# A change to a kernel

A Trainium2 kernel in raw Bass for eight cores. Each change is traced through the code before it is run; then its result is given, and at the end why.

## The inputs

From the reference program:

~~~python
kernel_name = 'mk_sandwich_d1_jaxref_1024_8283ee'
def setup_inputs(seed: int = 0):
    np.random.seed(seed)
    _w = jnp.asarray
    def _L0_attn_setup():
        import jax, jax.numpy as jnp
        import numpy as np
        D_MODEL = 1024
        N_HEADS = 16
        HEAD_DIM = 64
        WINDOW = 512
        ROPE_BASE = 10000.0
        def _rope_tables(L, hd, dtype):
            inv_freq = 1.0 / ROPE_BASE ** (jnp.arange(0, hd, 2, dtype=jnp.float32) / hd)
            freqs = jnp.arange(L, dtype=jnp.float32)[:, None] * inv_freq[None, :]
            cos = jnp.repeat(jnp.cos(freqs), 2, axis=-1).astype(dtype)
            sin = jnp.repeat(jnp.sin(freqs), 2, axis=-1).astype(dtype)
            return (cos, sin)
        def _rotate_half(x):
            x1 = x[..., ::2]
            x2 = x[..., 1::2]
            return jnp.stack((-x2, x1), axis=-1).reshape(x.shape)
        key = jax.random.key(seed)
        k1, k2, k3 = jax.random.split(key, 3)
        x = jax.random.normal(k1, (1, 4096, D_MODEL), jnp.float32)
        w_qkv = jax.random.normal(k2, (D_MODEL, 3 * D_MODEL), jnp.float32) * 0.02
        w_out = jax.random.normal(k3, (D_MODEL, D_MODEL), jnp.float32) * 0.02
        return {'x': x, 'w_qkv': w_qkv, 'w_out': w_out}
    _L0_attn_in = _L0_attn_setup()
    def _L0_ffn_setup():
        import jax, jax.numpy as jnp
        import numpy as np
        DIM = 1024
        def _reference_tuple_inner(x, W_r, W_k, W_v, mu_r, mu_k):
            B, T, C = x.shape
            x_prev = jnp.concatenate([jnp.zeros((B, 1, C), x.dtype), x[:, :-1, :]], axis=1)
            xr = mu_r * x + (1.0 - mu_r) * x_prev
            xk = mu_k * x + (1.0 - mu_k) * x_prev
            r = jax.nn.sigmoid(jnp.einsum('btc,dc->btd', xr, W_r))
            k = jnp.einsum('btc,dc->btd', xk, W_k)
            k_act = jnp.square(jax.nn.relu(k))
            out = r * jnp.einsum('btc,dc->btd', k_act, W_v)
            new_state = x[:, -1, :]
            return (out, new_state)
        key = jax.random.key(seed)
        ks = jax.random.split(key, 6)
        B, T, C = (8, 2048, DIM)
        x = jax.random.normal(ks[0], (B, T, C), dtype=jnp.float32)
        s = 1.0 / np.sqrt(C)
        W_r = jax.random.uniform(ks[1], (C, C), jnp.float32, -s, s)
        W_k = jax.random.uniform(ks[2], (C, C), jnp.float32, -s, s)
        W_v = jax.random.uniform(ks[3], (C, C), jnp.float32, -s, s)
        mu_r = jax.random.uniform(ks[4], (C,), jnp.float32)
        mu_k = jax.random.uniform(ks[5], (C,), jnp.float32)
        return {'x': x, 'W_r': W_r, 'W_k': W_k, 'W_v': W_v, 'mu_r': mu_r, 'mu_k': mu_k}
    _L0_ffn_in = _L0_ffn_setup()
    _d = {
        "L0_attn_x": _L0_attn_in["x"],
        "L0_attn_w_qkv": _L0_attn_in["w_qkv"],
        "L0_attn_w_out": _L0_attn_in["w_out"],
        "L0_ffn_W_r": _L0_ffn_in["W_r"],
        "L0_ffn_W_k": _L0_ffn_in["W_k"],
        "L0_ffn_W_v": _L0_ffn_in["W_v"],
        "L0_ffn_mu_r": _L0_ffn_in["mu_r"],
        "L0_ffn_mu_k": _L0_ffn_in["mu_k"],
    }
    _x0 = _d["L0_attn_x"]
    _d["L0_attn_x"] = jax.random.normal(jax.random.fold_in(jax.random.key(seed), 1), (4, 4096, 1024), dtype=_x0.dtype)
    del _x0
    return _d
~~~

## The kernel

This version passes the check below. Parts that the changes do not touch are left out, as marked.

~~~python
import numpy as np
import ml_dtypes
import concourse.bass as bass
import concourse.mybir as mybir
from concourse.bass_utils import run_bass_kernel_spmd
from contextlib import ExitStack
F32 = mybir.dt.float32
BF16 = mybir.dt.bfloat16
AF = mybir.ActivationFunctionType
ALU = mybir.AluOpType
AX = mybir.AxisListType
bfloat16 = ml_dtypes.bfloat16
D = 1024
NH = 16
HD = 64
EXT = 2560
NT = 20
QT0 = 3
NQ = NT - QT0
OUT_T = 2048
MASKV = -1e30
EPS = 1e-5
R = 8
RP = 6
SEMS = (
    "setup", "masks", "krows", "consts_on", "wk", "wv", "wq", "wo", "wff",
    "xA", "xB", "tabA", "tabB", "resA", "resB", "spA", "spB",
    "mv1", "rstd1", "xln", "mm", "emptyA", "emptyB", "nat",
    "sc", "mx", "nm", "rowE", "rowO", "st", "ex", "msk", "av", "oev",
    "mv2", "rstd2", "nb2", "t1n", "x2",
    "ld0", "ld1", "ld2", "ld3", "ld4", "ld5", "ld6", "ld7", "mv3", "rstd3", "xl2", "x2T", "mix", "mm2", "relu", "kact", "sg1", "sg2", "sig",
    "ff", "mv4", "rstd4", "nb4", "t2", "ob",
    "store0", "store1", "store2", "store3", "store4", "store5", "store6", "store7",
)
MM_SLOT = {"x": -2, "k0": 1, "k1": 3, "q0": 5, "kt": 6, "q1": 7, "m": 28, "v0": 9, "qt": 10, "v1": 11,
           "ot": 56, "w0": 57, "w1": 59}
STEP_SLOT = {"xload": -32, "tabload": -25, "stats1": -11, "rstd1": -10, "norm1": -7,
             "kodd": 7, "qodd": 11,
             "resload": 40, "stats2a": 58, "stats2b": 60, "rstd2": 61, "nb2": 62, "apply2": 63, "add2": 64, "spill": 65}
KV_SLOT = {"x": -2, "k0": 0, "k1": 1, "v0": 2, "v1": 3, "kt": 5, "kodd": 5,
           "xload": -24, "tabload": -23, "stats1": -6, "rstd1": -5, "norm1": -4}
ST_OFF = 31
AV_LAG = 3
N_FIRST = -30
N_LAST = 20 * (NT - 1) + 66
def slot_table():
    table = {}
    for t in range(NT):
        if t < QT0:
            for what, off in KV_SLOT.items():
                table[(what, 60 - 10 * (QT0 - t) + off)] = t
        else:
            for what, off in {**MM_SLOT, **STEP_SLOT}.items():
                table[(what, 20 * t + off)] = t
            for p in range(8):
                table[("s%d" % p, 20 * t + 12 + 2 * p)] = t
    return table
AT = slot_table()
def tile_at(n, what):
    return AT.get((what, n))
def mm_units():
    order = []
    for n in range(N_FIRST, N_LAST):
        for kind in MM_SLOT:
            t = tile_at(n, kind)
            if t is not None:
                order.append((kind, t))
    return {u: i for i, u in enumerate(order)}
MMI = mm_units()
def mm_no(kind, t):
    return MMI[(kind, t)] + 1
def pair_no(t, p):
    return (t - QT0) * 8 + p
def unit_at(n, lag):
    t, u = divmod(n - ST_OFF - lag, 20)
    g, kb = divmod(u, 5)
    if not QT0 <= t < NT or (t == QT0 and kb == 0):
        return None
    return t, g, kb
def unit_no(t, g, kb):
    if t == QT0:
        return g * 4 + kb - 1
    return 16 + (t - QT0 - 1) * 20 + g * 5 + kb
def mask_no(t, g, kb):
    if t == QT0:
        return g
    return 4 + (t - QT0 - 1) * 8 + g * 2 + (1 if kb == 4 else 0)
def group_no(t, g):
    return (t - QT0) * 4 + g
def rope_no(t, i):
    if t < QT0:
        return 2 * t + i
    return 6 + 4 * (t - QT0) + i
def build_nc():
    nc = bass.Bass("TRN2", target_bir_lowering=False)
    d_x = nc.dram_tensor("x_ext", [EXT, D], F32, kind="ExternalInput").ap()
    d_wqkv = nc.dram_tensor("wqkv", [D, 3 * D], F32, kind="ExternalInput").ap()
    d_wout = nc.dram_tensor("wout", [D, D], F32, kind="ExternalInput").ap()
    d_wr = nc.dram_tensor("wr", [D, D], F32, kind="ExternalInput").ap()
    d_wk = nc.dram_tensor("wk", [D, D], F32, kind="ExternalInput").ap()
    d_wv = nc.dram_tensor("wv", [D, D], F32, kind="ExternalInput").ap()
    d_tabs = nc.dram_tensor("tabs", [128, EXT], F32, kind="ExternalInput").ap()
    d_mus = nc.dram_tensor("mus", [128, 16], F32, kind="ExternalInput").ap()
    d_consts = nc.dram_tensor("consts", [128, 8], F32, kind="ExternalInput").ap()
    d_ident = nc.dram_tensor("ident", [128, 128], BF16, kind="ExternalInput").ap()
    d_mq = nc.dram_tensor("mq", [128, 5 * 640], BF16, kind="ExternalInput").ap()
    d_krows = nc.dram_tensor("krows", [64, 1024], BF16, kind="ExternalInput").ap()
    d_out = nc.dram_tensor("out", [OUT_T, D], F32, kind="ExternalOutput").ap()
    d_spill = nc.dram_tensor("x2spill", [NQ * 128, D], F32, kind="Internal").ap()
    es = ExitStack()
    S = {n: es.enter_context(nc.semaphore(n)) for n in SEMS}
# ... lines 112 to 118 left out
    with es:
        consts = es.enter_context(nc.sbuf_tensor("sb_consts", [128, 8], F32))
        mus = es.enter_context(nc.sbuf_tensor("sb_mus", [128, 16], F32))
        ident = es.enter_context(nc.sbuf_tensor("sb_ident", [128, 128], BF16))
        wbig = es.enter_context(nc.sbuf_tensor("wbig", [128, 24 * 1024], BF16))
        CE = consts[:, 2:3]
        CH = consts[:, 3:4]
        CHALO = consts[:, 5:6]
        def wslice(base, c, lo, n):
            return wbig[:, base * 8192 + c * 1024 + lo:base * 8192 + c * 1024 + lo + n]
        with ExitStack() as p1:
            def sb(name, shape, dt):
                return p1.enter_context(nc.sbuf_tensor(name, shape, dt))
# ... lines 132 to 139 left out
            xln = sb("xln", [128, 2048], BF16)
            xlt = sb("xlt", [128, 2048], BF16)
# ... lines 142 to 146 left out
            onat = sb("onat", [128, 1024], BF16)
            oTs = sb("oTs", [128, 1024], BF16)
# ... lines 149 to 158 left out
            PS = p1.enter_context(nc.psum_tensor("PS", [128, 4096], F32))
            PSf = PS.ap()
            PSb = PS.ap().bitcast(BF16)
            def mm_col(kind, t):
                return 3072 + (MMI[(kind, t)] % 2) * 512
            def empty_sem(kind, t):
                return S["emptyA"] if MMI[(kind, t)] % 2 == 0 else S["emptyB"]
            def empty_cnt(kind, t):
                return MMI[(kind, t)] // 2 + 1
            def wait_bank(pe, kind, t):
                i = MMI[(kind, t)]
                if i >= 2:
                    pe.wait_ge(S["emptyA"] if i % 2 == 0 else S["emptyB"], i // 2)
            def xsem(t):
                return S["xA"] if t % 2 == 0 else S["xB"]
            def tabsem(t):
                return S["tabA"] if t % 2 == 0 else S["tabB"]
            def ressem(t):
                return S["resA"] if t % 2 == 0 else S["resB"]
            def spsem(t):
                return S["spA"] if t % 2 == 0 else S["spB"]
            def odd_even_cnt(t, first):
                return 16 * ((t - first) // 2 + 1)
            def x_tile(t):
                return xb[:, (t % 2) * 1024:(t % 2) * 1024 + 1024]
            def x2_tile(t):
                return x2s[:, (t % 2) * 1024:(t % 2) * 1024 + 1024]
            def stat(tab, t, k, n):
                return tab[:, (t % 2) * 16 + k:(t % 2) * 16 + k + n]
# ... lines 188 to 200 left out
            def sync_p1(sync):
                for n in range(N_FIRST, N_LAST):
                    t = tile_at(n, "xload")
                    if t is not None:
                        if t >= 2:
                            sync.wait_ge(S["xln"], t - 1)
                        sync.dma_start(out=x_tile(t), in_=d_x[t * 128:(t + 1) * 128, :]).then_inc(xsem(t), 16)
                    if t == 0:
                        for dst, src in ((consts, d_consts), (mus, d_mus), (ident, d_ident)):
                            sync.dma_start(out=dst[:], in_=src).then_inc(S["setup"], 16)
                    if n == 30:
                        sync.wait_ge(S["wv"], 64)
                        sync.dma_start(out=bass.AP(kE, 64 * 8192, [[8192, 64], [1024, 8], [1, 1024]]),
                                       in_=bass.AP(d_krows.tensor, 0, [[1024, 64], [0, 8], [1, 1024]])).then_inc(S["krows"], 16)
                        sync.dma_start(out=bass.AP(kO, 0, [[8192, 64], [1024, 8], [1, 1024]]),
                                       in_=bass.AP(d_krows.tensor, 0, [[1024, 64], [0, 8], [1, 1024]])).then_inc(S["krows"], 16)
                        sync.dma_start(out=mqs[:], in_=d_mq).then_inc(S["masks"], 16)
                    t = tile_at(n, "tabload")
                    if t is not None:
                        if t >= 2:
                            done = "k1" if t - 2 < QT0 else "q1"
                            sync.wait_ge(empty_sem(done, t - 2), empty_cnt(done, t - 2))
                        sync.dma_start(out=tabs[:, (t % 2) * 128:(t % 2) * 128 + 128],
                                       in_=d_tabs[:, t * 128:(t + 1) * 128]).then_inc(tabsem(t), 16)
                    t = tile_at(n, "resload")
                    if t is not None:
                        if t >= QT0 + 2:
                            sync.wait_ge(spsem(t - 2), odd_even_cnt(t - 2, QT0))
                        sync.dma_start(out=x2_tile(t), in_=d_x[t * 128:(t + 1) * 128, :]).then_inc(ressem(t), 16)
                    t = tile_at(n, "m")
                    if t is not None:
                        par = (t % 2) * 1024
                        sync.wait_ge(empty_sem("m", t), empty_cnt("m", t))
                        sync.dma_start(out=bass.AP(qE, 64 * 2048 + par, [[2048, 1], [128, 8], [1, 128]]),
                                       in_=mT[64:72, :]).then_inc(S["rowE"], 16)
                        sync.dma_start(out=bass.AP(qO, par, [[2048, 1], [128, 8], [1, 128]]),
                                       in_=mT[0:8, :]).then_inc(S["rowO"], 16)
                    t = tile_at(n, "spill")
                    if t is not None:
                        sync.wait_ge(S["x2"], t - QT0 + 1)
                        sync.dma_start(out=d_spill[(t - 3) * 128:(t - 2) * 128, :], in_=x2_tile(t)).then_inc(spsem(t), 16)
            def transposes(pe, kind, t, src, base):
                col = 2 * mm_col(kind, t)
                for c in range(8):
                    last = pe.transpose(PSb[:, col + c * 128:col + (c + 1) * 128],
                                        src[:, base + c * 128:base + (c + 1) * 128], ident[:])
                last.then_inc(S["mm"], 1)
            def product(pe, kind, t, lhs, lbase, base, lo):
                col = mm_col(kind, t)
                for c in range(8):
                    last = pe.matmul(PSf[:, col:col + 512], lhs[:, lbase + c * 128:lbase + (c + 1) * 128],
                                     wslice(base, c, lo, 512), start=(c == 0), stop=(c == 7))
                last.then_inc(S["mm"], 1)
            def tensor_p1(pe):
                pe.wait_ge(S["setup"], 48)
                for n in range(N_FIRST, N_LAST):
                    for p in range(8):
                        t = tile_at(n, "s%d" % p)
                        if t is not None:
# ... lines 260 to 262 left out
                            if p == 0:
                                pe.wait_ge(empty_sem("kt", t), empty_cnt("kt", t))
                                pe.wait_ge(empty_sem("qt", t), empty_cnt("qt", t))
                            if pair_no(t, p) > 0:
                                pe.wait_ge(S["mx"], pair_no(t, p))
# ... lines 268 to 276 left out
                    if unit is not None:
                        t, g, kb = unit
                        no = unit_no(t, g, kb)
                        if g == 0 and kb == (1 if t == QT0 else 0):
                            pe.wait_ge(S["rowE"], 16 * (t - QT0 + 1))
                            pe.wait_ge(S["rowO"], 16 * (t - QT0 + 1))
                        if no >= 2:
                            pe.wait_ge(S["ex"], no - 1)
                        for i in range(4):
                            kk, qq = (kO, qO) if i % 2 else (kE, qE)
                            p = 2 * g + i // 2
                            kc = p * 1024 + ((t - 4 + kb) % R) * 128
                            qc = (t % 2) * 1024 + p * 128
                            last = pe.matmul(PSf[:, 1536 + (no % 2) * 512 + i * 128:1536 + (no % 2) * 512 + (i + 1) * 128],
                                             kk[:, kc:kc + 128], qq[:, qc:qc + 128], start=True, stop=True)
                        last.then_inc(S["st"], 1)
                    t = tile_at(n, "x")
                    if t is not None:
                        wait_bank(pe, "x", t)
                        pe.wait_ge(S["xln"], t + 1)
                        transposes(pe, "x", t, xln, (t % 2) * 1024)
                    t = tile_at(n, "k0")
                    if t is not None:
                        if t == 0:
                            pe.wait_ge(S["wk"], 64)
                        wait_bank(pe, "k0", t)
                        pe.wait_ge(empty_sem("x", t), empty_cnt("x", t))
                        product(pe, "k0", t, xlt, (t % 2) * 1024, 1, 0)
                    t = tile_at(n, "k1")
                    if t is not None:
                        wait_bank(pe, "k1", t)
                        product(pe, "k1", t, xlt, (t % 2) * 1024, 1, 512)
                    t = tile_at(n, "q0")
                    if t is not None:
                        if t == QT0:
                            pe.wait_ge(S["wq"], 64)
                        wait_bank(pe, "q0", t)
                        product(pe, "q0", t, xlt, (t % 2) * 1024, 0, 0)
                    t = tile_at(n, "kt")
                    if t is not None:
                        wait_bank(pe, "kt", t)
                        pe.wait_ge(S["nat"], rope_no(t, 1) + 1)
                        transposes(pe, "kt", t, knat, 0)
                    t = tile_at(n, "q1")
                    if t is not None:
                        wait_bank(pe, "q1", t)
                        product(pe, "q1", t, xlt, (t % 2) * 1024, 0, 512)
                    t = tile_at(n, "m")
                    if t is not None:
# ... lines 326 to 328 left out
                        pe.transpose(PSb[:, col:col + 128], nmb[:, (t % 2) * 128:(t % 2) * 128 + 128],
                                     ident[:]).then_inc(S["mm"], 1)
                    t = tile_at(n, "v0")
                    if t is not None:
                        if t == 0:
                            pe.wait_ge(S["wv"], 64)
                        wait_bank(pe, "v0", t)
                        product(pe, "v0", t, xlt, (t % 2) * 1024, 2, 0)
                    t = tile_at(n, "qt")
                    if t is not None:
                        wait_bank(pe, "qt", t)
                        pe.wait_ge(S["nat"], rope_no(t, 3) + 1)
                        transposes(pe, "qt", t, qnat, 0)
                    t = tile_at(n, "v1")
                    if t is not None:
                        wait_bank(pe, "v1", t)
                        product(pe, "v1", t, xlt, (t % 2) * 1024, 2, 512)
                    t = tile_at(n, "ot")
                    if t is not None:
                        wait_bank(pe, "ot", t)
                        pe.wait_ge(S["oev"], group_no(t, 3) + 1)
                        transposes(pe, "ot", t, onat, 0)
                    for h, kind in enumerate(("w0", "w1")):
                        t = tile_at(n, kind)
                        if t is not None:
                            if t == QT0:
                                pe.wait_ge(S["wo"], 64)
                            wait_bank(pe, kind, t)
                            pe.wait_ge(empty_sem("ot", t), empty_cnt("ot", t))
                            col = mm_col(kind, t)
                            for c in range(8):
                                last = pe.matmul(PSf[:, col:col + 512], oTs[:, c * 128:(c + 1) * 128],
                                                 wout_b[:, c * 1024 + h * 512:c * 1024 + h * 512 + 512],
                                                 start=(c == 0), stop=(c == 7))
                            last.then_inc(S["mm"], 1)
                    for lag in (AV_LAG + 1, AV_LAG):
                        unit = unit_at(n, lag)
                        if unit is None:
                            continue
                        t, g, kb = unit
                        no = unit_no(t, g, kb)
                        first = kb == (1 if t == QT0 else 0)
                        if first != (lag == AV_LAG + 1):
                            continue
# ... lines 373 to 376 left out
                        if first:
                            if g == 0:
                                pe.wait_ge(empty_sem("v1", t), empty_cnt("v1", t))
                            if group_no(t, g) > 0:
                                pe.wait_ge(S["oev"], group_no(t, g))
                        for i in range(4):
                            vc = ((t - 4 + kb) % R) * 1040 + (4 * g + i) * 65
# ... lines 384 to 388 left out
            def rope(ve, kind, t, i):
# ... lines 390 to 393 left out
                if no >= 2:
                    ve.wait_ge(S["nat"], no - 1)
                ve.wait_ge(S["mm"], mm_no(kind, t))
                ve.tensor_tensor(bass.AP(tmpA, toff, [[1024, 128], [64, 8], [32, 2], [1, 32]]),
                                 bass.AP(PS, base, [[4096, 128], [64, 8], [32, 2], [1, 32]]),
                                 bass.AP(tabs, tb, [[256, 128], [0, 8], [0, 2], [1, 32]]), ALU.mult)
                ve.tensor_tensor(bass.AP(tmpB, toff, [[1024, 128], [64, 8], [32, 2], [1, 32]]),
                                 bass.AP(PS, base + 32, [[4096, 128], [64, 8], [-32, 2], [1, 32]]),
                                 bass.AP(tabs, tb + 64, [[256, 128], [0, 8], [32, 2], [1, 32]]),
                                 ALU.mult).then_inc(empty_sem(kind, t), 1)
            def vector_p1(ve):
                ve.memset(nmf[:], 0.0)
# ... lines 406 to 410 left out
                for n in range(N_FIRST, N_LAST):
                    for p in range(8):
                        t = tile_at(n, "s%d" % p)
                        if t is not None:
# ... lines 415 to 428 left out
                            if p == 7:
                                par = (t % 2) * 128
                                ve.wait_ge(S["mx"], pair_no(t, p) + 1)
                                ve.tensor_tensor(nmb[:, par:par + 128], nmf[:], nmb[:, par:par + 128],
                                                 ALU.add).then_inc(S["nm"], 1)
                    unit = unit_at(n, AV_LAG + 1)
                    if unit is not None and unit[2] == 4:
                        t, g, kb = unit
                        ve.wait_ge(S["av"], unit_no(t, g, 4) + 1)
                        ve.reciprocal(rl[:], bass.AP(PS, 2560 + 64, [[4096, 128], [65, 4]]))
                        ve.drain()
                        if g == 0 and t > QT0:
                            ve.wait_ge(S["mm"], mm_no("ot", t - 1))
                        ve.tensor_tensor(bass.AP(onat, g * 256, [[1024, 128], [64, 4], [1, 64]]),
                                         bass.AP(PS, 2560, [[4096, 128], [65, 4], [1, 64]]),
                                         bass.AP(rl, 0, [[4, 128], [1, 4], [0, 64]]), ALU.mult).then_inc(S["oev"], 1)
                    for i, kind in ((0, "k0"), (1, "k1"), (2, "q0"), (3, "q1")):
                        t = tile_at(n, kind)
                        if t is not None:
                            if i == 0:
                                ve.wait_ge(tabsem(t), odd_even_cnt(t, 0))
                            rope(ve, kind, t, i)
                    t = tile_at(n, "m")
                    if t is not None:
                        col = 2 * mm_col("m", t)
                        ve.wait_ge(S["mm"], mm_no("m", t))
                        if t > QT0:
                            ve.wait_ge(S["rowE"], 16 * (t - QT0))
                            ve.wait_ge(S["rowO"], 16 * (t - QT0))
                        ve.tensor_copy(mT[:], PSb[:, col:col + 128]).then_inc(empty_sem("m", t), 1)
                    t = tile_at(n, "stats1")
                    if t is not None:
                        ve.wait_ge(xsem(t), odd_even_cnt(t, 0))
                        ve.bn_stats(stat(st1, t, 0, 6), x_tile(t)[:, 0:512])
                        ve.bn_stats(stat(st1, t, 6, 6), x_tile(t)[:, 512:1024])
                        ve.drain()
                        ve.bn_aggr(stat(st1, t, 12, 2), stat(st1, t, 0, 12)).then_inc(S["mv1"], 1)
                    t = tile_at(n, "norm1")
                    if t is not None:
                        ve.wait_ge(S["rstd1"], t + 1)
                        if t >= 2:
                            ve.wait_ge(S["mm"], mm_no("x", t - 2))
                        ve.tensor_scalar(xln[:, (t % 2) * 1024:(t % 2) * 1024 + 1024], x_tile(t), stat(st1, t, 12, 1),
                                         stat(st1, t, 14, 1), ALU.subtract, ALU.mult).then_inc(S["xln"], 1)
                    t = tile_at(n, "stats2a")
                    if t is not None:
                        ve.wait_ge(empty_sem("w0", t), empty_cnt("w0", t))
                        ve.bn_stats(stat(st2, t, 0, 6), t1[:, 0:512])
                    t = tile_at(n, "stats2b")
                    if t is not None:
                        ve.wait_ge(empty_sem("w1", t), empty_cnt("w1", t))
                        ve.bn_stats(stat(st2, t, 6, 6), t1[:, 512:1024])
                        ve.drain()
                        ve.bn_aggr(stat(st2, t, 12, 2), stat(st2, t, 0, 12)).then_inc(S["mv2"], 1)
                    t = tile_at(n, "nb2")
                    if t is not None:
                        ve.wait_ge(S["rstd2"], t - QT0 + 1)
                        ve.scalar_tensor_tensor(stat(st2, t, 15, 1), stat(st2, t, 12, 1), -1.0, stat(st2, t, 14, 1),
                                                ALU.mult, ALU.mult).then_inc(S["nb2"], 1)
            def rstd_of(sc, tab, t, done):
                sc.activation(stat(tab, t, 14, 1), stat(tab, t, 13, 1), AF.Ln, bias=CE, scale=1.0)
                sc.drain()
                sc.activation(stat(tab, t, 14, 1), stat(tab, t, 14, 1), AF.Exp, bias=0.0, scale=CH).then_inc(S[done], 1)
            def scalar_p1(sc):
                sc.wait_ge(S["setup"], 48)
                for n in range(N_FIRST, N_LAST):
                    unit = unit_at(n, 0)
                    if unit is not None:
                        t, g, kb = unit
                        no = unit_no(t, g, kb)
                        sc.wait_ge(S["st"], no + 1)
                        if no >= RP:
                            sc.wait_ge(S["av"], no - RP + 1)
                        halo = 4 <= t <= 7 and t - 4 + kb < 4
                        sc.activation(Pb[:, (no % RP) * 512:(no % RP) * 512 + 512],
                                      PSf[:, 1536 + (no % 2) * 512:2048 + (no % 2) * 512], AF.Exp,
                                      bias=CHALO if halo else 0.0, scale=0.125).then_inc(S["ex"], 1)
                    t = tile_at(n, "x")
                    if t is not None:
                        col = 2 * mm_col("x", t)
                        sc.wait_ge(S["mm"], mm_no("x", t))
                        sc.activation(xlt[:, (t % 2) * 1024:(t % 2) * 1024 + 1024], PSb[:, col:col + 1024],
                                      AF.Copy).then_inc(empty_sem("x", t), 1)
                    t = tile_at(n, "kt")
                    if t is not None:
                        col = 2 * mm_col("kt", t)
                        sc.wait_ge(S["mm"], mm_no("kt", t))
                        sc.activation(bass.AP(kE, (t % R) * 128, [[8192, 64], [1024, 8], [1, 128]]),
                                      PSb[0:64, col:col + 1024].rearrange("p (c f) -> p c f", c=8), AF.Copy)
                    t = tile_at(n, "kodd")
                    if t is not None:
                        col = 2 * mm_col("kt", t)
                        sc.wait_ge(S["mm"], mm_no("kt", t))
                        sc.activation(bass.AP(kO, 64 * 8192 + (t % R) * 128, [[8192, 64], [1024, 8], [1, 128]]),
                                      PSb[64:128, col:col + 1024].rearrange("p (c f) -> p c f", c=8),
                                      AF.Copy).then_inc(empty_sem("kt", t), 1)
                    for h, kind in enumerate(("v0", "v1")):
                        t = tile_at(n, kind)
                        if t is not None:
                            col = mm_col(kind, t)
                            sc.wait_ge(S["mm"], mm_no(kind, t))
                            sc.activation(bass.AP(v_aug, (t % R) * 1040 + h * 520, [[R * 1040, 128], [65, 8], [1, 64]]),
                                          PSf[:, col:col + 512].rearrange("p (h d) -> p h d", h=8),
                                          AF.Copy).then_inc(empty_sem(kind, t), 1)
                    t = tile_at(n, "qt")
                    if t is not None:
                        col = 2 * mm_col("qt", t)
                        par = (t % 2) * 1024
                        sc.wait_ge(S["mm"], mm_no("qt", t))
                        sc.activation(qE[0:64, par:par + 1024], PSb[0:64, col:col + 1024], AF.Copy)
                    t = tile_at(n, "qodd")
                    if t is not None:
                        col = 2 * mm_col("qt", t)
                        par = (t % 2) * 1024
                        sc.wait_ge(S["mm"], mm_no("qt", t))
                        sc.activation(qO[64:128, par:par + 1024], PSb[64:128, col:col + 1024],
                                      AF.Copy).then_inc(empty_sem("qt", t), 1)
                    t = tile_at(n, "ot")
                    if t is not None:
                        col = 2 * mm_col("ot", t)
                        sc.wait_ge(S["mm"], mm_no("ot", t))
                        sc.activation(oTs[:], PSb[:, col:col + 1024], AF.Copy).then_inc(empty_sem("ot", t), 1)
                    for h, kind in enumerate(("w0", "w1")):
                        t = tile_at(n, kind)
                        if t is not None:
                            col = mm_col(kind, t)
                            sc.wait_ge(S["mm"], mm_no(kind, t))
                            if t > QT0 and h == 0:
                                sc.wait_ge(S["x2"], t - QT0)
                            sc.activation(t1[:, h * 512:h * 512 + 512], PSf[:, col:col + 512],
                                          AF.Copy).then_inc(empty_sem(kind, t), 1)
                    t = tile_at(n, "rstd1")
                    if t is not None:
                        sc.wait_ge(S["mv1"], t + 1)
                        rstd_of(sc, st1, t, "rstd1")
                    t = tile_at(n, "rstd2")
                    if t is not None:
                        sc.wait_ge(S["mv2"], t - QT0 + 1)
                        rstd_of(sc, st2, t, "rstd2")
                    t = tile_at(n, "apply2")
                    if t is not None:
                        sc.wait_ge(S["nb2"], t - QT0 + 1)
                        sc.activation(t1[:], t1[:], AF.Identity, bias=stat(st2, t, 15, 1),
                                      scale=stat(st2, t, 14, 1)).then_inc(S["t1n"], 1)
            def weight_load(gp, dst, src, sem):
                for c in range(4):
                    gp.dma_start(out=dst[:, 2 * c:2 * c + 2, :], in_=src[:, 2 * c:2 * c + 2, :]).then_inc(S[sem], 16)
            def gpsimd_p1(gp):
# ... lines 577 to 583 left out
                for n in range(N_FIRST, N_LAST):
# ... lines 585 to 598 left out
                    for i, kind in ((0, "k0"), (1, "k1"), (2, "q0"), (3, "q1")):
                        t = tile_at(n, kind)
                        if t is not None:
                            no = rope_no(t, i)
                            toff = (no % 2) * 512
                            dst = knat if i < 2 else qnat
                            gp.wait_ge(empty_sem(kind, t), empty_cnt(kind, t))
                            if i == 0 and t > 0:
                                gp.wait_ge(S["mm"], mm_no("kt", t - 1))
                            if i == 2 and t > QT0:
                                gp.wait_ge(S["mm"], mm_no("qt", t - 1))
                            gp.tensor_tensor(dst[:, (i % 2) * 512:(i % 2) * 512 + 512], tmpA[:, toff:toff + 512],
                                             tmpB[:, toff:toff + 512], ALU.add).then_inc(S["nat"], 1)
                    t = tile_at(n, "add2")
                    if t is not None:
                        gp.wait_ge(S["t1n"], t - QT0 + 1)
                        gp.wait_ge(ressem(t), odd_even_cnt(t, QT0))
                        gp.tensor_tensor(x2_tile(t), x2_tile(t), t1[:], ALU.add).then_inc(S["x2"], 1)
                    t = tile_at(n, "v1")
                    if t == NT - 1:
                        gp.wait_ge(S["mm"], mm_no("v1", t))
                        for m, src in enumerate((d_wk, d_wr, d_wv)):
                            weight_load(gp, big[:, m], src.rearrange("(c p) f -> p c f", p=128), "wff")
# ... lines 622 to 627 left out
        with ExitStack() as p2:
            def sb(name, shape, dt):
                return p2.enter_context(nc.sbuf_tensor(name, shape, dt))
# ... lines 631 to 641 left out
            PS2 = p2.enter_context(nc.psum_tensor("PS2", [128, 4096], F32))
            PF = PS2.ap()
            PB2 = PS2.ap().bitcast(BF16)
            def ld_tile(i):
                return x2t[:, (i % 8) * 1024:(i % 8) * 1024 + 1024]
            def ld_sem(i):
                return S["ld%d" % (i % 8)]
            def store_sem(g):
                return S["store%d" % (g % 8)]
            def sp2sem(i):
                return S["spA"] if (i + 3) % 2 == 0 else S["spB"]
            def stat2(tab, i, k, n):
                return tab[:, (i % 2) * 16 + k:(i % 2) * 16 + k + n]
            def unit2(s, kind, i):
                return s * 24 + {"k": i, "r": 8 + i, "v": 16 + i}[kind]
            UNITS = ([("k", i) for i in range(8)] +
                     [("r", 0), ("r", 1), ("r", 2), ("r", 3), ("v", 0), ("v", 1), ("r", 4), ("r", 5),
                      ("v", 2), ("v", 3), ("r", 6), ("r", 7), ("v", 4), ("v", 5), ("v", 6), ("v", 7)])
            POS = {u: i for i, u in enumerate(UNITS)}
            def pos2(s, kind, i):
                return s * 24 + POS[(kind, i)]
            def bank2(s, kind, i):
                return (pos2(s, kind, i) % 6) * 512
            def owner(pos):
                s, i = divmod(pos, 24)
                kind, j = UNITS[i]
                return s, kind, j
            def sync_p2(sync):
                for i in range(17):
                    if i >= 8:
                        if i == 8:
                            sync.wait_ge(S["xl2"], 1)
                        else:
                            sync.wait_ge(store_sem(i - 9), 16 * ((i - 9) // 8 + 1))
                    sync.wait_ge(sp2sem(i), 16 * (i // 2 + 1))
                    sync.dma_start(out=ld_tile(i), in_=d_spill[i * 128:(i + 1) * 128, :]).then_inc(ld_sem(i), 16)
                    if i >= 8:
                        g = i - 8
                        sync.wait_ge(S["ob"], g + 1)
                        sync.dma_start(out=d_out[g * 128:(g + 1) * 128, :], in_=ld_tile(g + 1)).then_inc(
                            store_sem(g), 16)
                for g in range(9, 16):
                    sync.wait_ge(S["ob"], g + 1)
                    sync.dma_start(out=d_out[g * 128:(g + 1) * 128, :], in_=ld_tile(g + 1)).then_inc(store_sem(g), 16)
                for g in range(8):
                    sync.wait_ge(store_sem(g), 32)
            def turn_x2(pe, i):
                pe.wait_ge(S["xl2"], i + 1)
                if i >= 2:
                    pe.wait_ge(S["x2T"], i - 1)
                col = 2 * (3072 + (i % 2) * 512)
                for c in range(8):
                    last = pe.transpose(PB2[:, col + c * 128:col + (c + 1) * 128],
                                        xl2[:, (i % 2) * 1024 + c * 128:(i % 2) * 1024 + (c + 1) * 128], ident[:])
                last.then_inc(S["mm"], 1)
            def free_bank2(pe, pos):
                if pos >= 6:
                    s, kind, j = owner(pos - 6)
                    if kind == "k":
                        pe.wait_ge(S["kact"], s * 8 + j + 1)
                    if kind == "r":
                        pe.wait_ge(S["sg1"], s * 8 + j + 1)
                    if kind == "v":
                        pe.wait_ge(S["ff"], s * 8 + j + 1)
# ... lines 706 to 739 left out
            def ln3(ve, i):
                ve.wait_ge(ld_sem(i), 16 * (i // 8 + 1))
                ve.bn_stats(stat2(st3, i, 0, 6), ld_tile(i)[:, 0:512])
                ve.bn_stats(stat2(st3, i, 6, 6), ld_tile(i)[:, 512:1024])
                ve.drain()
                ve.bn_aggr(stat2(st3, i, 12, 2), stat2(st3, i, 0, 12)).then_inc(S["mv3"], 1)
            def norm3(ve, i):
                ve.wait_ge(S["rstd3"], i + 1)
                if i >= 2:
                    ve.wait_ge(S["mm"], mm_no("w1", NT - 1) + i - 1)
                ve.tensor_scalar(xl2[:, (i % 2) * 1024:(i % 2) * 1024 + 1024], ld_tile(i), stat2(st3, i, 12, 1),
                                 stat2(st3, i, 14, 1), ALU.subtract, ALU.mult).then_inc(S["xl2"], 1)
            def carry(ve, s):
                cur = (s % 2) * 4160
                prv = ((s - 1) % 2) * 4160
                ve.wait_ge(S["x2T"], 1 + 4 * s)
                ve.tensor_copy(bass.AP(x2T, cur + 7, [[8320, 128], [520, 8], [1, 1]]),
                               bass.AP(x2T, prv + 519, [[8320, 128], [520, 8], [1, 1]]))
            def mix_diff(ve, s):
                cur = (s % 2) * 4160
                ve.wait_ge(S["x2T"], 5 + 4 * s)
                ve.drain()
                ve.tensor_tensor(bass.AP(dbuf, 0, [[4096, 128], [512, 8], [1, 512]]),
                                 bass.AP(x2T, cur + 8, [[8320, 128], [520, 8], [1, 512]]),
                                 bass.AP(x2T, cur + 7, [[8320, 128], [520, 8], [1, 512]]), ALU.subtract)
                ve.drain()
            def mix_chunk(ve, s, c):
                cur = (s % 2) * 4160
                xo = (s % 2) * 4096
                xp = bass.AP(x2T, cur + c * 520 + 7, [[8320, 128], [1, 512]])
                if s >= 2 and c == 0:
                    ve.wait_ge(S["mm2"], pos2(s - 2, "r", 7) + 1)
                ve.scalar_tensor_tensor(xrT[:, xo + c * 512:xo + c * 512 + 512], dbuf[:, c * 512:(c + 1) * 512],
                                        mus[:, c:c + 1], xp, ALU.mult, ALU.add)
                last = ve.scalar_tensor_tensor(xkT[:, xo + c * 512:xo + c * 512 + 512], dbuf[:, c * 512:(c + 1) * 512],
                                               mus[:, 8 + c:9 + c], xp, ALU.mult, ALU.add)
                if c == 7:
                    last.then_inc(S["mix"], 1)
# ... lines 778 to 792 left out
            def nb4(ve, g):
                ve.wait_ge(S["rstd4"], g + 1)
                ve.scalar_tensor_tensor(stat2(st4, g, 15, 1), stat2(st4, g, 12, 1), -1.0, stat2(st4, g, 14, 1),
                                        ALU.mult, ALU.mult).then_inc(S["nb4"], 1)
            def vector_p2(ve):
# ... lines 798 to 806 left out
                for s in range(4):
# ... lines 808 to 822 left out
                    nb4(ve, 4 * s + 3)
            def rstd2(sc, tab, i, done):
                sc.activation(stat2(tab, i, 14, 1), stat2(tab, i, 13, 1), AF.Ln, bias=CE, scale=1.0)
                sc.drain()
                sc.activation(stat2(tab, i, 14, 1), stat2(tab, i, 14, 1), AF.Exp, bias=0.0, scale=CH).then_inc(S[done], 1)
            def x2T_out(sc, i):
                col = 2 * (3072 + (i % 2) * 512)
                sc.wait_ge(S["mm"], mm_no("w1", NT - 1) + i + 1)
                src = PB2[:, col:col + 1024].rearrange("p (c f) -> p c f", c=8)
                if i == 0:
                    sc.activation(bass.AP(x2T, 7, [[8320, 128], [520, 8], [1, 1]]), src[:, :, 127:128],
                                  AF.Copy).then_inc(S["x2T"], 1)
                else:
                    s, o = divmod(i - 1, 4)
                    if s >= 2:
                        sc.wait_ge(S["mix"], s - 1)
                    sc.activation(bass.AP(x2T, (s % 2) * 4160 + 8 + o * 128, [[8320, 128], [520, 8], [1, 128]]), src,
                                  AF.Copy).then_inc(S["x2T"], 1)
            def kact_out(sc, s, j):
                col = bank2(s, "k", j)
                sc.wait_ge(S["mm2"], pos2(s, "k", j) + 1)
                sc.activation(PF[:, col:col + 512], PF[:, col:col + 512], AF.Relu).then_inc(S["relu"], 1)
                sc.wait_ge(S["relu"], s * 8 + j + 1)
                if s > 0 and j == 0:
                    sc.wait_ge(S["mm2"], pos2(s - 1, "v", 7) + 1)
                sc.activation(kaT[:, j * 512:(j + 1) * 512], PF[:, col:col + 512], AF.Square).then_inc(S["kact"], 1)
            def sig_out(sc, s, j):
                no = s * 8 + j
                col = bank2(s, "r", j)
                r = rb[:, (no % 4) * 512:(no % 4) * 512 + 512]
                sc.wait_ge(S["mm2"], pos2(s, "r", j) + 1)
                if no >= 4:
                    sc.wait_ge(S["ff"], no - 3)
                sc.activation(r, PF[:, col:col + 512], AF.Exp, bias=0.0, scale=-1.0).then_inc(S["sg1"], 1)
                sc.wait_ge(S["sg1"], no + 1)
                sc.activation(r, r, AF.Ln, bias=1.0, scale=1.0).then_inc(S["sg2"], 1)
                sc.wait_ge(S["sg2"], no + 1)
                sc.activation(r, r, AF.Exp, bias=0.0, scale=-1.0).then_inc(S["sig"], 1)
            def t2_out(sc, g):
                fo = (g % 2) * 1024
                sc.wait_ge(S["mv4"], g + 1)
                rstd2(sc, st4, g, "rstd4")
                sc.wait_ge(S["nb4"], g + 1)
                sc.activation(ffb[:, fo:fo + 1024], ffb[:, fo:fo + 1024], AF.Identity, bias=stat2(st4, g, 15, 1),
                              scale=stat2(st4, g, 14, 1)).then_inc(S["t2"], 1)
# ... lines 868 to 891 left out
            def gpsimd_p2(gp):
                for g in range(16):
                    fo = (g % 2) * 1024
                    gp.wait_ge(S["t2"], g + 1)
                    gp.tensor_tensor(ld_tile(g + 1), ld_tile(g + 1), ffb[:, fo:fo + 1024], ALU.add).then_inc(S["ob"], 1)
# ... lines 897 to 930 left out
def _consts_for(half):
    consts = np.zeros((128, 8), np.float32)
    consts[:, 2] = EPS
    consts[:, 3] = -0.5
    consts[:, 5] = 0.0 if half else MASKV
    return consts
def _tabs_for(pos):
    p = np.maximum(pos, 0).astype(np.float64)
    inv_freq = 1.0 / 10000.0 ** (np.arange(0, HD, 2, dtype=np.float64) / HD)
    fr = p[:, None] * inv_freq[None, :]
    cos = np.cos(fr)
    sin = np.sin(fr)
    t = np.zeros((EXT, 128), np.float32)
    t[:, 0:32] = cos
    t[:, 32:64] = cos
    t[:, 64:96] = -sin
    t[:, 96:128] = sin
    return t
def _tabs_sbufmajor(t):
    out = np.zeros((128, EXT), np.float32)
    for j in range(NT):
        out[:, j * 128:(j + 1) * 128] = t[j * 128:(j + 1) * 128, :]
    return out
def _mq_for(half):
    ii = np.arange(128)
    first = np.where(ii[None, :] >= ii[:, None] + 1, 0.0, MASKV).astype(np.float32)
    diag = np.where(ii[None, :] <= ii[:, None], 0.0, MASKV).astype(np.float32)
    out = np.zeros((128, 5, 640), np.float32)
    out[:, :, 0:128] = first[:, None, :]
    out[:, :, 512:640] = diag[:, None, :]
    if half == 0:
        for q in range(4):
            out[:, q, 0:(4 - q) * 128] = MASKV
    return out.reshape(128, 5 * 640).astype(bfloat16)
# ... lines 965 to 1000 left out
~~~

## The check

Each version is built for the chip and then run in the instruction-level simulator with its race detector on. The run must end, and the outputs must be finite and agree with the reference within bounds. A version can fail by a data race, a semaphore race, a deadlock, NaN or inf, wrong values, a read of memory that it has not written, or a refusal by the build. The simulator fills memory that was never written with NaN and refuses most reads of bytes that still belong to an earlier tile.

## Change 1, to the kernel above

~~~diff
--- before.py
+++ after.py
@@ -24,7 +24,7 @@
 RP = 6
 SEMS = (
     "setup", "masks", "krows", "consts_on", "wk", "wv", "wq", "wo", "wff",
-    "xA", "xB", "tabA", "tabB", "resA", "resB", "spA", "spB",
+    "xA", "xB", "xtA", "xtB", "oT", "tabA", "tabB", "resA", "resB", "spA", "spB",
     "mv1", "rstd1", "xln", "mm", "emptyA", "emptyB", "nat",
     "sc", "mx", "nm", "rowE", "rowO", "st", "ex", "msk", "av", "oev",
     "mv2", "rstd2", "nb2", "t1n", "x2",
@@ -32,17 +32,17 @@
     "ff", "mv4", "rstd4", "nb4", "t2", "ob",
     "store0", "store1", "store2", "store3", "store4", "store5", "store6", "store7",
 )
-MM_SLOT = {"x": -2, "k0": 1, "k1": 3, "q0": 5, "kt": 6, "q1": 7, "m": 28, "v0": 9, "qt": 10, "v1": 11,
-           "ot": 56, "w0": 57, "w1": 59}
-STEP_SLOT = {"xload": -32, "tabload": -25, "stats1": -11, "rstd1": -10, "norm1": -7,
+MM_SLOT = {"k0": 1, "k1": 3, "q0": 5, "kt": 6, "q1": 7, "m": 28, "v0": 9, "qt": 10, "v1": 11,
+           "w0": 59, "w1": 61}
+STEP_SLOT = {"xload": -32, "xt": -5, "ot": 56, "tabload": -25, "stats1": -11, "rstd1": -10, "norm1": -7,
              "kodd": 7, "qodd": 11,
-             "resload": 40, "stats2a": 58, "stats2b": 60, "rstd2": 61, "nb2": 62, "apply2": 63, "add2": 64, "spill": 65}
-KV_SLOT = {"x": -2, "k0": 0, "k1": 1, "v0": 2, "v1": 3, "kt": 5, "kodd": 5,
-           "xload": -24, "tabload": -23, "stats1": -6, "rstd1": -5, "norm1": -4}
+             "resload": 40, "stats2a": 60, "stats2b": 62, "rstd2": 63, "nb2": 64, "apply2": 65, "add2": 66, "spill": 67}
+KV_SLOT = {"k0": 0, "k1": 1, "v0": 2, "v1": 3, "kt": 5, "kodd": 5,
+           "xload": -24, "tabload": -23, "stats1": -6, "rstd1": -5, "norm1": -4, "xt": -3}
 ST_OFF = 31
 AV_LAG = 3
 N_FIRST = -30
-N_LAST = 20 * (NT - 1) + 66
+N_LAST = 20 * (NT - 1) + 68
 def slot_table():
     table = {}
     for t in range(NT):
@@ -171,6 +171,8 @@
                     pe.wait_ge(S["emptyA"] if i % 2 == 0 else S["emptyB"], i // 2)
             def xsem(t):
                 return S["xA"] if t % 2 == 0 else S["xB"]
+            def xtsem(t):
+                return S["xtA"] if t % 2 == 0 else S["xtB"]
             def tabsem(t):
                 return S["tabA"] if t % 2 == 0 else S["tabB"]
             def ressem(t):
@@ -215,6 +217,21 @@
                         sync.dma_start(out=bass.AP(kO, 0, [[8192, 64], [1024, 8], [1, 1024]]),
                                        in_=bass.AP(d_krows.tensor, 0, [[1024, 64], [0, 8], [1, 1024]])).then_inc(S["krows"], 16)
                         sync.dma_start(out=mqs[:], in_=d_mq).then_inc(S["masks"], 16)
+                    t = tile_at(n, "xt")
+                    if t is not None:
+                        par = (t % 2) * 1024
+                        sync.wait_ge(S["xln"], t + 1)
+                        if t >= 2:
+                            sync.wait_ge(S["mm"], mm_no("v1", t - 2))
+                        sync.dma_start_transpose(out=bass.AP(xlt, par, [[2048, 128], [128, 8], [1, 128]]),
+                                                 in_=xln[:, par:par + 1024]).then_inc(xtsem(t), 16)
+                    t = tile_at(n, "ot")
+                    if t is not None:
+                        sync.wait_ge(S["oev"], group_no(t, 3) + 1)
+                        if t > QT0:
+                            sync.wait_ge(S["mm"], mm_no("w1", t - 1))
+                        sync.dma_start_transpose(out=bass.AP(oTs, 0, [[1024, 128], [128, 8], [1, 128]]),
+                                                 in_=onat[:]).then_inc(S["oT"], 16)
                     t = tile_at(n, "tabload")
                     if t is not None:
                         if t >= 2:
@@ -290,17 +307,12 @@
                             last = pe.matmul(PSf[:, 1536 + (no % 2) * 512 + i * 128:1536 + (no % 2) * 512 + (i + 1) * 128],
                                              kk[:, kc:kc + 128], qq[:, qc:qc + 128], start=True, stop=True)
                         last.then_inc(S["st"], 1)
-                    t = tile_at(n, "x")
-                    if t is not None:
-                        wait_bank(pe, "x", t)
-                        pe.wait_ge(S["xln"], t + 1)
-                        transposes(pe, "x", t, xln, (t % 2) * 1024)
                     t = tile_at(n, "k0")
                     if t is not None:
                         if t == 0:
                             pe.wait_ge(S["wk"], 64)
                         wait_bank(pe, "k0", t)
-                        pe.wait_ge(empty_sem("x", t), empty_cnt("x", t))
+                        pe.wait_ge(xtsem(t), odd_even_cnt(t, 0))
                         product(pe, "k0", t, xlt, (t % 2) * 1024, 1, 0)
                     t = tile_at(n, "k1")
                     if t is not None:
@@ -343,18 +355,13 @@
                     if t is not None:
                         wait_bank(pe, "v1", t)
                         product(pe, "v1", t, xlt, (t % 2) * 1024, 2, 512)
-                    t = tile_at(n, "ot")
-                    if t is not None:
-                        wait_bank(pe, "ot", t)
-                        pe.wait_ge(S["oev"], group_no(t, 3) + 1)
-                        transposes(pe, "ot", t, onat, 0)
                     for h, kind in enumerate(("w0", "w1")):
                         t = tile_at(n, kind)
                         if t is not None:
                             if t == QT0:
                                 pe.wait_ge(S["wo"], 64)
                             wait_bank(pe, kind, t)
-                            pe.wait_ge(empty_sem("ot", t), empty_cnt("ot", t))
+                            pe.wait_ge(S["oT"], 16 * (t - QT0 + 1))
                             col = mm_col(kind, t)
                             for c in range(8):
                                 last = pe.matmul(PSf[:, col:col + 512], oTs[:, c * 128:(c + 1) * 128],
@@ -438,7 +445,7 @@
                         ve.reciprocal(rl[:], bass.AP(PS, 2560 + 64, [[4096, 128], [65, 4]]))
                         ve.drain()
                         if g == 0 and t > QT0:
-                            ve.wait_ge(S["mm"], mm_no("ot", t - 1))
+                            ve.wait_ge(S["oT"], 16 * (t - QT0))
                         ve.tensor_tensor(bass.AP(onat, g * 256, [[1024, 128], [64, 4], [1, 64]]),
                                          bass.AP(PS, 2560, [[4096, 128], [65, 4], [1, 64]]),
                                          bass.AP(rl, 0, [[4, 128], [1, 4], [0, 64]]), ALU.mult).then_inc(S["oev"], 1)
@@ -467,7 +474,7 @@
                     if t is not None:
                         ve.wait_ge(S["rstd1"], t + 1)
                         if t >= 2:
-                            ve.wait_ge(S["mm"], mm_no("x", t - 2))
+                            ve.wait_ge(xtsem(t), odd_even_cnt(t - 2, 0))
                         ve.tensor_scalar(xln[:, (t % 2) * 1024:(t % 2) * 1024 + 1024], x_tile(t), stat(st1, t, 12, 1),
                                          stat(st1, t, 14, 1), ALU.subtract, ALU.mult).then_inc(S["xln"], 1)
                     t = tile_at(n, "stats2a")
@@ -503,12 +510,6 @@
                         sc.activation(Pb[:, (no % RP) * 512:(no % RP) * 512 + 512],
                                       PSf[:, 1536 + (no % 2) * 512:2048 + (no % 2) * 512], AF.Exp,
                                       bias=CHALO if halo else 0.0, scale=0.125).then_inc(S["ex"], 1)
-                    t = tile_at(n, "x")
-                    if t is not None:
-                        col = 2 * mm_col("x", t)
-                        sc.wait_ge(S["mm"], mm_no("x", t))
-                        sc.activation(xlt[:, (t % 2) * 1024:(t % 2) * 1024 + 1024], PSb[:, col:col + 1024],
-                                      AF.Copy).then_inc(empty_sem("x", t), 1)
                     t = tile_at(n, "kt")
                     if t is not None:
                         col = 2 * mm_col("kt", t)
@@ -543,11 +544,6 @@
                         sc.wait_ge(S["mm"], mm_no("qt", t))
                         sc.activation(qO[64:128, par:par + 1024], PSb[64:128, col:col + 1024],
                                       AF.Copy).then_inc(empty_sem("qt", t), 1)
-                    t = tile_at(n, "ot")
-                    if t is not None:
-                        col = 2 * mm_col("ot", t)
-                        sc.wait_ge(S["mm"], mm_no("ot", t))
-                        sc.activation(oTs[:], PSb[:, col:col + 1024], AF.Copy).then_inc(empty_sem("ot", t), 1)
                     for h, kind in enumerate(("w0", "w1")):
                         t = tile_at(n, kind)
                         if t is not None:
~~~

### Trace

1. The hunks, in order.
   - `SEMS` gains `xtA`, `xtB`, `oT`.
   - `MM_SLOT` loses `x` and `ot`; `w0`/`w1` move to 59/61. `STEP_SLOT` gains `xt` -5 and `ot` 56, and the layer-norm tail moves by 2. `KV_SLOT` loses `x` and gains `xt` -3. `N_LAST` grows by 2.
   - `xtsem` is added.
   - `sync_p1` gains two `dma_start_transpose` blocks, `xln` to `xlt` and `onat` to `oTs`, ahead of `tabload`.
   - `tensor_p1` loses both transpose units; `k0` waits on `xtsem`, `w0`/`w1` on `oT`.
   - `vector_p1`: the guards on `onat` and `xln` move to `oT` and `xtsem`.
   - `scalar_p1` loses the copies into `xlt` and `oTs`.

2. Bank numbering. `MMI` is rebuilt from the smaller `MM_SLOT`. The first units are k0(0) at n=30 → 0, k1(0) at 31 → 1, v0(0) → 2, v1(0) → 3, kt(0) at 35 → 4, k0(1) at 40 → 5, k1(1) at 41 → 6. Column and empty count both come from `MMI`, and unit i waits for the release of i-2, so increments on one empty semaphore stay ordered. The last unit is w1(19) at 380+61=441, so the phase 2 counts based on `mm_no("w1", NT - 1)` still name the end of phase 1. This is consistent.

3. Who writes `xlt` before k0 reads it? `xt` writes it after `sync.wait_ge(S["xln"], t + 1)`, and k0 waits `xtsem(t)` for `odd_even_cnt(t, 0)`: 16 for tiles 0 and 1, 32 for 2 and 3, 160 for 18 and 19. The full 16 per DMA is required, which is what the Trainium skill's DMA page asks before data counts as landed. Overwriting needs `mm_no("v1", t - 2)`; v1 is the last product that reads `xlt` both for key tiles (slot 3) and for query tiles (slot 11, after q1 at 7). Two transfers on one parity are never in flight together, because v1(t-2) follows k0(t-2), which already waited for the earlier one. The data edges hold.

4. `xln` reuse: norm1(t) waits for `odd_even_cnt(t - 2, 0)` on the same parity. xt(t) itself needs norm1(t), so no later increment can satisfy that wait. `onat` and `oTs`: for tile 3, ot waits for oev of group 3, and w0 waits `oT` 16; for tile 4, vector waits 16 before group 0, and ot(4) waits for mm of w1(3). For tile 19 the PE wait is 16*17=272. Each count can be met only by its own DMA. No race appears here.

5. Could two transposing streams corrupt each other? The Trainium skill's DMA page says transposes issued from different streams must be serialized. Both new transposes are issued by sync, hence one stream, and no printed line issues another. Both are bf16, from 128 partitions into SBUF. Whether the builder accepts the three-dimensional output for the transpose is not shown by the printed code, and it is left open.

6. Sync now carries a producer for PE as well as its own blocking waits, so its program order has to be walked. Key tile t is based at 30, 40, 50 for t=0, 1, 2; tile 3 is based at 60. The sync events are:
   - n=6, 7: xload(0) and the three `setup` loads, tabload(0). n=16, 17: xload(1), tabload(1).
   - n=26: xload(2), waits `xln` 1.
   - n=27: xt(0), then tabload(2), which waits for k1(0)'s release.
   - n=28: xload(3), waits `xln` 2.
   - n=30: krows and masks, waits `wv`.
   - n=35: tabload(3).
   - n=37: xt(1).
   - n=47: xt(2); n=48: xload(4); n=55: xt(3), then tabload(4).

7. Does n=27 block? Within that trip xt is printed before tabload, so xt(0) is issued first. It lets k0(0), k1(0) and the ropes at n=30 and 31 run, and k1(0)'s release admits tabload(2). This closes.

8. Does n=28 block? `xln` 2 is norm1(1) at n=36 on vector, after the ropes of tile 0 and stats1(1) at 34. It needs rstd1(1) at n=35 on scalar, behind v0(0), v1(0) and kt(0). Those need xt(0), already issued, tables 0, already loaded, and the weight and gpsimd work, whose start-up lines are partly left out. Nothing printed there needs a later sync event. The krows step waits only for `wv`. Sync can reach n=35.

9. What does n=35 wait for? With t=3: `done = "k1" if t - 2 < QT0 else "q1"`, and t-2=1 is below 3, so `sync.wait_ge(empty_sem("k1", 1), ...)`. k1(1) is unit 6, so the semaphore is `emptyA` and the count 6//2+1=4. The even units are k0(0), v0(0), kt(0), k1(1); the fourth increment is k1(1)'s own, attached to the second multiply of its rope. Could it arrive by another route? Unit 8 uses the same bank but waits for unit 6 first. It cannot.

10. What does k1(1) need? Vector waits `mm_no("k1", 1)`. PE issues k1(1) at n=41, after k0(1) at n=40 in its in-order program. k0(1) now executes `pe.wait_ge(xtsem(1), 16)`, on `xtB`. The only increments of `xtB` come from xt of odd tiles, the first being xt(1) at 60-20-3 = n=37. The printed `sync_p1` is complete and puts that two trips after n=35.

11. The cycle is therefore: sync at tabload(3) waits for k1(1)'s release; that waits for PE's k1(1), behind k0(1); k0(1) waits for xt(1); xt(1) is behind tabload(3) on sync. No timing changes it, since every edge is program order or a wait with a single supplier. The removed path ran through PE and scalar (`transposes` for `x`, then the copy to `xlt`), which did not depend on sync passing n=35.

12. Remaining places, briefly. tabload(4) at 55 waits for k1(2) at 51, whose xt(2) sits at 47, so that order is sound. tabload(5) at 75 waits for q1(3) at 67, with xt(3) at 55. ot(t) at 20t+56 follows the last oev at 20t+54 and w1(t-1) at 20t+41. The shifted tail gives w0 59, stats2a 60, w1 61, stats2b 62, spill 67, with resload(t+2) at 20t+80. Only the junction from key tiles to tile 3 closes a loop.

13. The loop in step 11 is certain on every schedule and comes early, before any attention output. Acceptance of the transpose operands by the build is an unproved alternative that no line supports as a fault. The forecast is a deadlock, with sync held on `emptyA` at 4 and PE held on `xtB` at 16.

Verdict before the run: it deadlocks (chance of passing: 3 in 100).

### Result

The version deadlocked.

~~~text
DeadlockException: Deadlock detected!
simulate(): machine quiescent with 5 timeline(s) still parked — deadlock:
  Core 0: PE waits for SP, SP waits for ACT, ACT waits for PE.
  Core 0: PE is stuck at I-429 (EventSemaphore, just before kernel.py:268): xtB (Sem112) is 0 and must be >= 16. SP I-92 (DmaTransposeAnt, kernel.py:226) would add 16, but comes 3 instructions after I-89, where SP is stuck; 9 more instructions would add to it.
  Core 0: SP is stuck at I-89 (EventSemaphore, just before kernel.py:240): emptyA (Sem124) is 3 and must be >= 4. ACT I-8041 (Activation, kernel.py:531) would add 1, but comes 3 instructions after I-8038, where ACT is stuck; 97 more instructions would add to it.
  Core 0: ACT is stuck at I-8038 (EventSemaphore, just before kernel.py:531): mm (Sem123) is 5 and must be >= 8. PE I-437 (Matmult, kernel.py:268) would add 1, but comes 8 instructions after I-429, where PE is stuck; 213 more instructions would add to it.
  Core 0: DVE is stuck at I-6501 (EventSemaphore, just before kernel.py:404): mm (Sem123) is 5 and must be >= 6. PE I-437 (Matmult, kernel.py:268) would add 1, but comes 8 instructions after I-429, where PE is stuck; 213 more instructions would add to it.
  Core 0: PL is stuck at I-9540 (EventSemaphore, just before kernel.py:606): emptyB (Sem125) is 2 and must be >= 3. ACT I-8039 (Activation, kernel.py:531) would add 1, but comes 1 instruction after I-8038, where ACT is stuck; 98 more instructions would add to it.
~~~

## Trying a fix

Steps 9 to 11 found it: PE lacks `xtB` 16 from xt(1), I-92, behind SP's tabload(3) wait, I-89, for `emptyA` 4. The named ACT I-8041 is v1(1); k1(1) owes the fourth count, behind DVE's `mm` 6. tabload(3) must follow xt(1).

~~~diff
--- before.py
+++ after.py
@@ -35,5 +35,5 @@
 MM_SLOT = {"k0": 1, "k1": 3, "q0": 5, "kt": 6, "q1": 7, "m": 28, "v0": 9, "qt": 10, "v1": 11,
            "w0": 59, "w1": 61}
-STEP_SLOT = {"xload": -32, "xt": -5, "ot": 56, "tabload": -25, "stats1": -11, "rstd1": -10, "norm1": -7,
+STEP_SLOT = {"xload": -32, "xt": -5, "ot": 56, "tabload": -22, "stats1": -11, "rstd1": -10, "norm1": -7,
              "kodd": 7, "qodd": 11,
              "resload": 40, "stats2a": 60, "stats2b": 62, "rstd2": 63, "nb2": 64, "apply2": 65, "add2": 66, "spill": 67}
~~~

tabload(3) moves from n=35 to 38, after xt(1) at 37 and before k0(3) at 61. xt(1) needs only `xln` 2, which xload(3) already awaited. Later tables load at 20t-22, after q1(t-2) at 20t-33 and before k0(t) at 20t+1; no count changes. The transposes passed the build, but the deadlock hid most of their results: a wrong element order in the three-dimensional output would show as wrong values. That is the main remaining risk. Chance of passing: 80 in 100.

The patched version passed the check.

The run confirms the build, the absence of a deadlock, and the outputs in the simulator; the patched version was not run on a chip. Moving `"tabload"` to -22 cures the fault and keeps the change, giving up three slots of table lead. "Later tables load at 20t-22, after q1(t-2)" is false for tile 4: `done` is `"k1"` there, and k1(2) stands at 51, before 58. An earlier `xt` in `KV_SLOT` is untested.

## Why change 1 failed

The rule comes from the code: one issuing engine runs its waits and transfers in program order, so a wait there may not need work that depends on a transfer issued later on that engine. Before the change, `xlt` came through PE and scalar, so the early `tabload(3)` wait held back no producer of the tile 1 of `xlt` that k1(1) reads. A chip would hang too, since the Trainium skill's DMA page has semaphore waits done on the issuing sequencer before dispatch (not run).

The trace in hindsight. The trace's forecast of a deadlock was right, and steps 9 to 11 decided it. Step 13's park values match the message. The runs settle two doubts: the build accepted the three-dimensional transpose output left open in step 5, and SP did reach n=35, where step 8 leaned on start-up lines partly left out. The patch moves the table load of every query tile, so its pass does not test what step 12 says of tabload(4) and tabload(5) at their old slots. The pass agrees with steps 3 and 4 on the data edges, in the simulator only. It also clears the element order that the try's forecast named as its main risk.

To carry over. When a producer moves onto a queue that already holds blocking waits, list that queue's events by slot, especially where two slot tables meet, and check that no earlier wait needs work that depends on the new producer's later output.
